# A change to a kernel

A Trainium2 kernel in raw Bass. Each change is traced through the code before it is run; then its result is given, and at the end why.

## The inputs

From the reference program:

~~~python
kernel_name = 'mk_decoder_preln_d1_seqx_r8_8033e1'
~~~

The reference program's inputs, by name, type and shape:

~~~text
x: float32 [8, 256, 128]
ctx_1024: float32 [8, 1601, 128]
fside_BxS2_0: float32 [8, 1601]
L0_attn_WQ_w: float32 [128, 128]
L0_attn_WQ_b: float32 [128]
L0_attn_WK_w: float32 [128, 128]
L0_attn_WK_b: float32 [128]
L0_attn_WV_w: float32 [128, 128]
L0_attn_WV_b: float32 [128]
L0_attn_Wo_w: float32 [128, 128]
L0_attn_Wo_b: float32 [128]
L0_xattn_wq: float32 [128, 128]
L0_xattn_bq: float32 [128]
L0_xattn_wk: float32 [128, 128]
L0_xattn_bk: float32 [128]
L0_xattn_wv: float32 [128, 128]
L0_xattn_bv: float32 [128]
L0_xattn_wo: float32 [128, 128]
L0_xattn_bo: float32 [128]
L0_ffn_gate_w: float32 [8, 128]
L0_ffn_w_gate: float32 [8, 128, 256]
L0_ffn_w_up: float32 [8, 128, 256]
L0_ffn_w_down: float32 [8, 256, 128]
~~~

## The kernel

This version passes the check below. Parts that the changes do not touch are left out, as marked.

~~~python
from contextlib import ExitStack
import numpy as np
import concourse.bass as bass
from concourse import mybir
F32 = mybir.dt.float32
BF16 = mybir.dt.bfloat16
F32R = mybir.dt.float32r
ALU = mybir.AluOpType
ACT = mybir.ActivationFunctionType
AX = mybir.AxisListType
B, T, D, H = 8, 256, 128, 16
DK = D // H
S2 = 1601
E, F = 8, 256
N = B * T
P = 128
NT = N // P
TT = T // P
EPS = 1e-5
SCALE = DK ** -0.5
MASKED = -1e30
G = 4
GJ = 2 * G
KT = -(-S2 // P)
# ... lines 25 to 33 left out
Q_PART = [1, 1, 2, 2, 3, 1]
NPROD = len(K_PART)
PROWS = NPROD * DK
MP = 3
KROWS = MP + PROWS
HALF = P // 2
LOG_SHIFT = 20
CK = 512
NC = N // CK
CT = CK // P
def sems(nc, ctx, names):
    return [ctx.enter_context(nc.semaphore(n)) for n in names.split()]
class Context:
    STORES = NPROD + 1
    LOG_STEPS = 6
    def __init__(self, nc, ctx):
        def sb(name, shape, dt=F32):
            return ctx.enter_context(nc.sbuf_tensor("c_" + name, shape, dt))
        self.wk, self.wv, self.bk, self.bv = sb("wk", [D, D]), sb("wv", [D, D]), sb("bk", [D, 1]), sb("bv", [P, D])
        self.cx = [sb(f"ctx{i}", [D, S2]) for i in range(2)]
        self.keys, self.rest = sb("keys", [D, S2]), sb("rest", [D, S2])
# ... lines 55 to 63 left out
        self.ctx_in, self.stored = [in0, in1], [st0, st1]
    def load(self, sp, io, b, i):
        src = io["ctxT"][:, b * S2:(b + 1) * S2] if isinstance(b, int) else \
            io["ctxT"][:, bass.ds(b * S2, S2)]
        sp.dma_start(self.cx[i][:], src).then_inc(self.ctx_in[i], 16)
    def load_first(self, sp, io):
        for dst, src in ((self.wk, io["xwk"]), (self.bk, io["xbk"]), (self.wv, io["xwv"]),
                         (self.bv, io["xbv"])):
# ... lines 72 to 76 left out
        one = slice(b, b + 1) if isinstance(b, int) else bass.ds(b, 1)
        ready = {1: self.first, 2: self.second, 3: self.third}
# ... lines 79 to 85 left out
    def store_log(self, sp, scr):
        sp.wait_ge(self.log_steps, self.LOG_STEPS)
        for j in range(MP):
            sp.dma_start(scr["lw"][:, j, :, :],
                         self.lp[j][:].unsqueeze(1).broadcast_to([B, 2, S2]))\
              .then_inc(self.stored_log, 16)
# ... lines 92 to 163 left out
    def __init__(self, nc, ctx, tag, kb, qb):
        self.kb, self.qb = kb, qb
        self.stored = sems(nc, ctx, f"{tag}_stored0 {tag}_stored1")
        self.filled = ctx.enter_context(nc.semaphore(f"{tag}_filled"))
        self.loaded = sems(nc, ctx, " ".join(f"{tag}_load_in{i}" for i in range(len(kb))))
        self.fills = 2 * len(kb)
# ... lines 170 to 173 left out
def store_parts(sp, operands, early, late, stored, ready=((None, 0),) * 3):
    o = slice(early, N) if late else slice(0, early)
    for which, (sem, value) in enumerate(ready):
        if sem is not None:
            sp.wait_ge(sem, value)
        for dst, part, parts in operands:
# ... lines 180 to 182 left out
def load_self_operands(sp, scr, stacks, b, s):
    toks = slice(b * T, (b + 1) * T) if isinstance(b, int) else bass.ds(b * T, T)
    sp.dma_start(stacks.kb[s][0:2 * PROWS, :, :],
                 scr["ks_self"][:, :, :, toks].rearrange("e r n t -> (e r) n t")).then_inc(stacks.loaded[s], 16)
    for par in range(2):
        sp.dma_start(stacks.qb[s][PROWS * par:PROWS * (par + 1), par, :, :],
                     scr["qs_self"][DK * par:DK * (par + 1), :, :, toks].rearrange("d r n t -> (d r) n t"))\
          .then_inc(stacks.loaded[s], 16)
def load_cross_keys(sp, scr, stacks, b, g):
    one = slice(b, b + 1) if isinstance(b, int) else bass.ds(b, 1)
    for par in range(2):
        sp.dma_start(stacks.kb[g][HALF * par:HALF * par + PROWS, :, :],
                     scr["ks"][one, DK * par:DK * (par + 1), :, 2 * g:2 * g + 2, :]
# ... lines 196 to 201 stand in the diff
        self.mv = ctx.enter_context(nc.sbuf_tensor(tag + "meanvar", [P, NT, 2], F32))
        self.rs = ctx.enter_context(nc.sbuf_tensor(tag + "rstd", [P, NT, 2], F32))
        self.eps = ctx.enter_context(nc.sbuf_tensor(tag + "eps", [P, 1], F32))
        self.counted, self.stats, self.rooted, self.ready, self.turned, self.out = sems(
            nc, ctx, " ".join(tag + n for n in "counted_s stats_s rooted_s ready_s turned_s out_s".split()))
def norm_stats(dve, nm, x, b):
    for n in range(TT):
        t = slice(TT * b + n, TT * b + n + 1) if isinstance(b, int) else bass.ds(b * TT + n, 1)
        dve.bn_stats(nm.st[:, t, :].rearrange("p t s -> p (t s)"),
                     x[:, t, :].rearrange("p t d -> p (t d)")).then_inc(nm.counted, 1)
def norm_aggregate(dve, nm, tiles):
    if tiles[0] == 0:
        dve.memset(nm.eps[:], EPS).then_inc(nm.stats, 1)
    dve.wait_ge(nm.counted, tiles[-1] + 1)
    for t in tiles:
        dve.bn_aggr(nm.mv[:, t, :], nm.st[:, t, :]).then_inc(nm.stats, 1)
EARLY_TILES, LAST_TILES = range(NT - TT), range(NT - TT, NT)
def norm_vector(dve, nm, x, xn, roots):
    dve.wait_ge(nm.rooted, roots)
    dve.reciprocal(nm.rs[:, :, 1], nm.rs[:, :, 0]).then_inc(nm.rooted, 1)
    dve.wait_ge(nm.rooted, roots + 1)
    for t in range(NT):
        dve.tensor_scalar(xn[:, t, :], x[:, t, :], nm.mv[:, t, 0:1], nm.rs[:, t, 1:2],
                          ALU.subtract, ALU.mult).then_inc(nm.ready, 1)
def norm_scalar_root(act, nm, tiles):
    act.wait_ge(nm.stats, 1 + tiles[-1] + 1)
    o = slice(tiles[0], tiles[-1] + 1)
    act.activation(nm.rs[:, o, 0], nm.mv[:, o, 1], ACT.Sqrt, bias=nm.eps[:]).then_inc(nm.rooted, 1)
def norm_scalar_out(act, nm, bank2, xnT, c):
    act.wait_ge(nm.turned, c + 1)
    act.copy(xnT[:, c * CK:(c + 1) * CK], bank2[c % 2]).then_inc(nm.out, 1)
def norm_tensor(pe, nm, xn, ident, bank2, c):
    pe.wait_ge(nm.ready, CT * (c + 1))
    if c >= 2:
        pe.wait_ge(nm.out, c - 1)
# ... lines 237 to 242 stand in the diff
        def sb(name, shape, dt=F32):
            return ctx.enter_context(nc.sbuf_tensor("p_" + name, shape, dt))
        names = ["q", "q_swap", "k", "k_swap"]
        w = {n: sb("w" + n, [D, D]) for n in names}
        bias = {n: sb("b" + n, [D, 1]) for n in names}
        wv, bv = sb("wv", [D, D]), sb("bv", [P, D])
        rot = {n: sb("rot" + n, [D, T]) for n in names}
        turned = [[sb(f"t{n}{i}", [D, CK]) for i in range(2)] for n in "qk"]
        part = [operands[0][1], operands[1][1]]
        rest = [sb(f"rest{n}", [D, CK]) for n in "qk"]
        mask32 = sb("mask32", [P, 2, P])
        nm = Norm(nc, ctx, "p_n_")
# ... lines 255 to 260 left out
        with nc.Block() as block:
# ... lines 262 to 338 left out
            def _(dve):
# ... lines 340 to 355 left out
                for c in range(NC):
# ... lines 357 to 373 left out
                    dve.tensor_tensor(
# ... lines 375 to 377 left out
                        .broadcast_to([P, CT, H, DK]), ALU.add).then_inc(drained, 1)
                    for i in range(2):
                        dve.wait_ge(first, 2 * c + i + 1)
                        if c:
# ... lines 382 to 392 stand in the diff
    pe.wait_ge(drained, use - 2)
    for n, t in enumerate(tiles):
        mm = pe.transpose(bank[:, n * P:(n + 1) * P], y[:, t, :], ident[:])
    mm.then_inc(filled, 1)
def tensor_output(pe, filled, drained, use, turned, tiles, bank, yT, wo):
    pe.wait_ge(drained, turned + 1)
    pe.wait_ge(drained, use - 2)
# ... lines 400 to 413 stand in the diff
                    bank[:, 0:len(tiles) * P].rearrange("p (t q) -> p t q", q=P)).then_inc(drained, 1)
def vector_output(dve, filled, drained, use, tiles, bank, x, b):
    n = len(tiles)
    part = x[:, TT * b + tiles[0]:TT * b + tiles[0] + n, :] if isinstance(b, int) else \
# ... lines 418 to 427 left out
def self_ring(u, first, last):
# ... lines 429 to 439 left out
    if u >= 5:
        jobs += [("context values", c) for c in ([0], [1, 2], [3])[u - 5]]
    if not last and u == 5:
        jobs.append(("maxima", 0))
# ... lines 444 to 455 stand in the diff
        kb, qb = stacks.kb, stacks.qb
# ... lines 457 to 459 left out
        nmax, nrest, zero = (sb(n, [P, 2, 2 * GJ]) for n in ("nmax", "nrest", "zero"))
        mparts = sb("mparts", [P, 2, MP, 2 * GJ], BF16)
        mrows = sb("mrows", [4 * MP * GJ, P], BF16)
        ub = [sb(f"u{i}", [P, T]) for i in range(2)]
        rec = [sb(f"rec{i}", [P, TT, 4]) for i in range(2)]
# ... lines 465 to 471 left out
        load_in = stacks.loaded
        values_in = sems(nc, ctx, "s_values_in0 s_values_in1")
        S = S4.rearrange("p (u c w) -> p u c w", u=2, c=2)
        MC = 2 * GJ * MP
        NL = 3
# ... lines 477 to 482 stand in the diff
                def load_values(b, s):
                    vsrc = v_all[:, TT * b:TT * (b + 1)] if isinstance(b, int) else \
                        v_all[:, bass.ds(b * TT, TT)]
                    sp.dma_start(vv[s][:].rearrange("p t h v -> p (t h v)"),
                                 vsrc.rearrange("p t h v -> p (t h v)")).then_inc(values_in[s], 16)
# ... lines 488 to 493 left out
                load_values(0, 0)
                store_parts(sp, operands, N // 2, 1, stacks.stored)
# ... lines 496 to 501 stand in the diff
                    if not first and not last:
                        sp.wait_ge(scored, SU * b)
                        load_self_operands(sp, scr, stacks, b + 1, 1 - s)
                        sp.wait_ge(valued, SU * b)
                        load_values(b + 1, 1 - s)
# ... lines 507 to 523 stand in the diff
                    par, qt, gj, cnt = self_banks()[a]
# ... lines 525 to 562 left out
                def batch(b, s, half, first, last):
                    n0, rb = b * SU, (SA + 1 + CH if first else SA + 1 + SRING - 3)
                    use, k = base(b, first), 0
                    for u in range(SU):
# ... lines 567 to 586 left out
                        for kind, a in self_ring(u, first, last):
# ... lines 588 to 594 left out
                            elif kind == "context keys":
                                context.tensor_keys(pe, filled, drained, use + k, ring[r], s, half, a)
# ... lines 597 to 606 stand in the diff
                            else:
                                tensor_output(pe, filled, drained, use + k, turned, a, ring[r],
                                              yT, wo)
                            k += 1
                        if u == 1:
                            pe.wait_ge(values_in[s], (half + 1) * 16)
                        if u > 0:
                            values(n0 + u - 1, u - 1, s, None if first and u == 1 else b * G + (u - 1) // 2)
# ... lines 615 to 625 stand in the diff
                    act.wait_ge(valued, gn * 2 + 2)
                    if wait:
                        act.wait_ge(normed, gn - 1)
                    act.copy(ub[group % 2][:], U[:, 0:T]).then_inc(evac, 1)
                def batch(b, s, half, first, last):
                    for u in range(SU):
# ... lines 632 to 643 left out
                        if u == 4:
# ... lines 645 to 651 stand in the diff
                    pool.wait_ge(drained, use)
                    pool.tensor_tensor(mparts[:, :, 0, :], nmax[:], zero[:], ALU.add).then_inc(msplit, 1)
# ... lines 654 to 661 left out
                pool.memset(zero[:], 0.0).then_inc(set_up, 1)
                pool.tensor_tensor(x[:], x[:], bo[:].unsqueeze(1).broadcast_to([P, NT, D]), ALU.add)\
                    .then_inc(biased, 1)
                pool.wait_ge(set_up, 1)
                split(0, SA)
# ... lines 667 to 684 stand in the diff
                    par, qt, gj, cnt = self_banks()[a]
# ... lines 686 to 703 left out
                def batch(b, s, half, first, last):
                    use, rb, k = base(b, first), (SA + 1 + CH if first else SA + 1 + SRING - 3), 0
                    for u in range(SU):
                        for kind, a in self_ring(u, first, last):
# ... lines 708 to 712 left out
                            elif kind == "context keys":
                                context.vector_keys(dve, filled, drained, use + k, ring[r], a, b, first)
# ... lines 715 to 814 stand in the diff
def cross_banks():
# ... lines 816 to 818 left out
    one, total = EARLY + 3 * KT, (G + 1) * XA
# ... lines 820 to 832 left out
    if kt in (5, 7) and g == 0 and not first:
# ... lines 834 to 837 left out
def cross_uses(first, last):
    return sum(len(cross_ring(g, kt, first, last)) for g in range(G) for kt in range(KT))
def over_batches(eng, batch):
    batch(0, True, False)
# ... lines 842 to 848 stand in the diff
            return ctx.enter_context(nc.sbuf_tensor("x_" + name, shape, dt))
        kb, qb = stacks.kb, stacks.qb
        vv = [sb(f"v{i}", [P, KT, 4, VW]) for i in range(G)]
# ... lines 852 to 854 left out
        nmax, nrest, zero = (sb(n, [P, 2, 2 * TT]) for n in ("nmax", "nrest", "zero"))
        mparts = sb("mparts", [P, 2, MP, 2 * TT], BF16)
        mrows = sb("mrows", [4 * MP * TT, P], BF16)
        ub = [sb(f"u{i}", [P, T]) for i in range(2)]
        rec = [sb(f"rec{i}", [P, TT, 4]) for i in range(2)]
        y = sb("y", [P, TT, D])
        yT = sb("yT", [D, TT, P])
        (w_in, set_up, filled, drained, maxed, scored, exped, valued, evac, normed, msplit) = sems(
# ... lines 863 to 872 stand in the diff
        assert UM % 3 == 0
# ... lines 874 to 877 left out
        AFTER = PRO + U0 + (B - 2) * UM + UL
# ... lines 879 to 919 stand in the diff
                                    maxima_rows(n, (g + 1) % G)
                                n = n + 1
                over_batches(sp, batch)
            @block.tensor
            def _(pe):
                def scores_rows(use, r, g, a, wait):
# ... lines 926 to 939 left out
                    mm.then_inc(filled, 1)
                def turn_maxima(use, r, groups):
                    pe.wait_ge(msplit, groups * 4)
                    pe.wait_ge(drained, use - 2)
# ... lines 944 to 951 stand in the diff
                    for par in range(2):
                        for j in range(2):
                            t = 2 * j + par
                            mm = pe.matmul(U[32 * t:32 * t + VW, 0:T], vv[g][0:m, kt, t, :],
# ... lines 956 to 979 left out
                def batch(b, first, last):
                    use, k = base(b, first), 0
                    for g in range(G):
                        for kt in range(KT):
# ... lines 984 to 988 left out
                            for kind, a in jobs:
# ... lines 990 to 992 left out
                                if a == 0:
                                    pe.wait_ge(load_in[(g + ahead) % G],
# ... lines 995 to 997 left out
                            if tail and u + 1 < UNITS:
# ... lines 999 to 1007 stand in the diff
                                    continue
                                elif kind == "maxima":
# ... lines 1010 to 1018 left out
                                else:
                                    tensor_output(pe, filled, drained, use + k, turned, a, ring[r],
                                                  yT, wo)
# ... lines 1022 to 1028 stand in the diff
                tensor_turn(pe, filled, drained, n, AFTER, range(TT), ring[n % 3], y, ident)
                tensor_output(pe, filled, drained, n + 1, n, range(TT), ring[(n + 1) % 3], yT, wo)
            @block.scalar
            def _(act):
# ... lines 1033 to 1138 left out
class Experts:
    def __init__(self, nc, ctx):
        def sb(name, shape):
            return ctx.enter_context(nc.sbuf_tensor("e_" + name, shape, F32))
        self.wr, self.rank = sb("wr", [D, E]), sb("rank", [P, E])
        self.wg, self.wu, self.wd = sb("wg", [D, E, F]), sb("wu", [D, E, F]), sb("wd", [P, E, FT, D])
        self.w_in, = sems(nc, ctx, "e_w_in")
    def load(self, sp, io):
        for dst, src in ((self.wr, io["wr"]), (self.rank, io["rank"]), (self.wg, io["wg"]),
                         (self.wu, io["wu"]), (self.wd, io["wd"])):
            sp.dma_start(dst[:], src).then_inc(self.w_in, 16)
    def self_stacks(self):
        keys = self.wd[:].rearrange("p e f d -> p (e f d)").bitcast(BF16)
        queries = [w[:].rearrange("p e f -> p (e f)").bitcast(BF16) for w in (self.wg, self.wu)]
        return ([keys[:, i * GJ * T:(i + 1) * GJ * T].rearrange("p (n t) -> p n t", n=GJ) for i in range(2)],
                [q[:, 0:2 * GJ * T].rearrange("p (c n t) -> p c n t", c=2, n=GJ) for q in queries])
def expert_stage(nc, io, banks, x, xn, xnT, ident, out, nm, experts):
    with ExitStack() as ctx:
        def sb(name, shape, dt=F32):
            return ctx.enter_context(nc.sbuf_tensor("e_" + name, shape, dt))
        wr, rank, wg, wu, wd, w_in = (experts.wr, experts.rank, experts.wg, experts.wu, experts.wd,
                                      experts.w_in)
# ... lines 1161 to 1182 left out
                def store(c):
                    sp.wait_ge(added, (c + 1) * E * CT)
                    dst = out[c * CK:(c + 1) * CK, :] if isinstance(c, int) else out[bass.ds(c * CK, CK), :]
                    sp.dma_start(dst.rearrange("(t p) d -> p t d", p=P), tiles(res, c))\
                      .then_inc(stored_out, 16)
# ... lines 1188 to 1228 left out
                def piece(c, first):
                    for e in range(E):
                        for f in range(FT):
                            hidden_units(c, FT * e + f, first)
                        if e > 0:
                            down(c, e - 1, first)
                        elif not first:
                            down(c - 1, E - 1, False)
# ... lines 1237 to 1257 left out
                def piece(c, first):
                    for k in range(HU):
                        act.wait_ge(up, 2 * (c * HU + k) + 1)
                        if not (first and k < 2):
                            act.wait_ge(hidden, c * HU + k - 1)
                        act.activation(act_out[k % 2][:], gate[k % 2], ACT.Silu).then_inc(silued, 1)
                        if first and k % FT == 0 and k // FT + AHEAD < E:
                            split_weights(k // FT + AHEAD)
# ... lines 1266 to 1360 left out
def decoder_layer(nc, io, out):
    with ExitStack() as ctx:
        def sb(name, shape, dt=F32):
            return ctx.enter_context(nc.sbuf_tensor(name, shape, dt))
        def scratch(name, shape, dt):
            return nc.dram_tensor(name, shape, dt, kind="Internal").ap()
        scr = {
# ... lines 1368 to 1372 left out
            "qs_self": scratch("scr_qs_self", [2 * DK, NPROD, GJ, N], BF16),
        }
        x, xn, xnT = sb("x", [P, NT, D]), sb("xn", [P, NT, D]), sb("xnT", [D, N])
# ... lines 1376 to 1382 stand in the diff
        ring = [ctx.enter_context(nc.psum_tensor(f"ring{i}", [P, 512], F32)) for i in range(3)]
# ... lines 1384 to 1390 stand in the diff
                [held.enter_context(nc.sbuf_tensor(f"x_q{i}", [P, 2, T], BF16)) for i in range(G)])
            lent = [k[:].rearrange("p j k -> p (j k)")[:, 0:N] for k in cross_stacks.kb] + \
# ... lines 1393 to 1408 stand in the diff
    perm = np.array([(4 * g + 2 * j + par) * DK + d
                     for par in range(2) for d in range(DK) for g in range(G) for j in range(2)])
# ... lines 1411 to 1447 left out
    arrays, io = {}, {}
# ... lines 1449 to 1451 left out
        io[name] = nc.dram_tensor(f"in_{name}", a.shape, mybir.dt.from_np(a.dtype),
                                  kind="ExternalInput").ap()
# ... lines 1454 to 1457 left out
~~~

## The check

Each version is built for the chip and then run in the instruction-level simulator with its race detector on. The run must end, and the outputs must be finite and agree with the reference within bounds. A version can fail by a data race, a semaphore race, a deadlock, NaN or inf, wrong values, a read of memory that it has not written, or a refusal by the build. The simulator fills memory that was never written with NaN and refuses most reads of bytes that still belong to an earlier tile.

## Change 1, to the kernel above

~~~diff
--- before.py
+++ after.py
@@ -196,6 +196,12 @@
                      .rearrange("o d r j k -> (o d r) j k")).then_inc(stacks.loaded[g], 16)
         sp.dma_start(stacks.kb[g][HALF * par + PROWS:HALF * par + KROWS, :, :],
                      scr["lw"][one].rearrange("o m j k -> (o m) j k")).then_inc(stacks.loaded[g], 16)
+def load_cross_queries(sp, scr, stacks, b, g):
+    toks = slice(b * T, (b + 1) * T) if isinstance(b, int) else bass.ds(b * T, T)
+    for par in range(2):
+        sp.dma_start(stacks.qb[g][HALF * par:HALF * par + PROWS, :, :],
+                     scr["qs"][DK * par:DK * (par + 1), :, 2 * g:2 * g + 2, toks]
+                     .rearrange("d r n t -> (d r) n t")).then_inc(stacks.loaded[g], 16)
 class Norm:
     def __init__(self, nc, ctx, tag):
         self.st = ctx.enter_context(nc.sbuf_tensor(tag + "stats", [P, NT, 6], F32))
@@ -237,6 +243,81 @@
     for t in range(CT):
         mm = pe.transpose(bank2[c % 2][:, t * P:(t + 1) * P], xn[:, CT * c + t, :], ident[:])
     mm.then_inc(nm.turned, 1)
+class Queries:
+    def __init__(self, nc, ctx):
+        def sb(name, shape, dt=F32):
+            return ctx.enter_context(nc.sbuf_tensor("q_" + name, shape, dt))
+        self.w, self.b, self.sb, self.bo = sb("w", [D, D]), sb("b", [D, 1]), sb("sb", [D, 1]), sb("bo", [P, D])
+        self.st, self.mv, self.rs = sb("stats", [P, TT, 6]), sb("meanvar", [P, TT, 2]), sb("rstd", [P, TT])
+        self.xn, self.xnT = sb("xn", [P, TT, D]), sb("xnT", [D, T])
+        self.whole, self.rest, self.zero = sb("whole", [D, T]), sb("rest", [D, T]), sb("zero", [D, T])
+        self.part = [sb(f"part{j}", [D, T], BF16) for j in range(3)]
+        (self.w_in, self.scaled, self.counted, self.stats, self.seen, self.rooted, self.ready,
+         self.cleared, self.split, self.biased) = sems(
+            nc, ctx, "q_w_in q_scaled q_counted q_stats q_seen q_rooted q_ready q_cleared q_split q_biased")
+    def tile(self, x, c, n):
+        t = slice(TT * c + n, TT * c + n + 1) if isinstance(c, int) else bass.ds(c * TT + n, 1)
+        return x[:, t, :].rearrange("p t d -> p (t d)")
+    def load(self, sp, io):
+        for dst, src in ((self.w, io["xwq"]), (self.b, io["xbq"]), (self.bo, io["xbo"])):
+            sp.dma_start(dst[:], src).then_inc(self.w_in, 16)
+    def store(self, sp, scr, stored, c):
+        toks = slice(c * T, (c + 1) * T) if isinstance(c, int) else bass.ds(c * T, T)
+        sp.wait_ge(self.split, c * 4 + 4)
+        for r in range(NPROD):
+            sp.dma_start(scr["qs"][:, r, :, toks], self.part[Q_PART[r] - 1][:]).then_inc(stored, 16)
+    def vector_scale(self, dve):
+        dve.wait_ge(self.w_in, 48)
+        dve.tensor_scalar(self.sb[:], self.b[:], SCALE, None, ALU.mult).then_inc(self.scaled, 1)
+        dve.wait_ge(self.scaled, 1)
+    def vector_stats(self, dve, x, c):
+        for n in range(TT):
+            dve.bn_stats(self.st[:, n, :], self.tile(x, c, n)).then_inc(self.counted, 1)
+        dve.wait_ge(self.counted, c * TT + TT)
+        for n in range(TT):
+            dve.bn_aggr(self.mv[:, n, :], self.st[:, n, :]).then_inc(self.stats, 1)
+    def vector_norm(self, dve, x, c):
+        dve.wait_ge(self.rooted, c + 1)
+        for n in range(TT):
+            dve.tensor_scalar(self.xn[:, n, :], self.tile(x, c, n), self.mv[:, n, 0:1], self.rs[:, n:n + 1],
+                              ALU.subtract, ALU.mult).then_inc(self.ready, 1)
+    def vector_turned(self, dve, bank):
+        return dve.tensor_copy(self.xnT[:], bank[:, T:2 * T])
+    def vector_whole(self, dve, bank, c):
+        if not isinstance(c, int) or c > 0:
+            dve.wait_ge(self.split, c * 4)
+        return dve.tensor_scalar(self.whole[:], bank[:, T:2 * T], SCALE, self.sb[:], ALU.mult, ALU.add)
+    def tensor_turn(self, pe, bank, c, ident):
+        pe.wait_ge(self.ready, c * TT + TT)
+        for n in range(TT):
+            mm = pe.transpose(bank[:, T + n * P:T + (n + 1) * P], self.xn[:, n, :], ident[:])
+        return mm
+    def tensor_project(self, pe, drained, turned, bank):
+        pe.wait_ge(drained, turned + 1)
+        return pe.matmul(bank[:, T:2 * T], self.w[:], self.xnT[:], start=True, stop=True)
+    def pool_clear(self, pool):
+        pool.memset(self.zero[:], 0.0).then_inc(self.cleared, 1)
+    def pool_root(self, pool, c):
+        pool.wait_ge(self.stats, c * TT + TT)
+        pool.sem_inc(self.seen, 1)
+        pool.tensor_scalar(self.rs[:], self.mv[:, :, 1], EPS, -0.5, ALU.add, ALU.pow).then_inc(self.rooted, 1)
+    def pool_split(self, pool, drained, use, stored, c):
+        if not isinstance(c, int) or c > 0:
+            pool.wait_ge(stored, c * (16 * NPROD))
+        pool.wait_ge(drained, use + 1)
+        pool.tensor_tensor(self.part[0][:], self.whole[:], self.zero[:], ALU.add).then_inc(self.split, 1)
+        pool.wait_ge(self.split, c * 4 + 1)
+        pool.tensor_tensor(self.rest[:], self.whole[:], self.part[0][:], ALU.subtract).then_inc(self.split, 1)
+        pool.wait_ge(self.split, c * 4 + 2)
+        pool.tensor_tensor(self.part[1][:], self.rest[:], self.zero[:], ALU.add).then_inc(self.split, 1)
+        pool.wait_ge(self.split, c * 4 + 3)
+        pool.tensor_tensor(self.part[2][:], self.rest[:], self.part[1][:], ALU.subtract).then_inc(self.split, 1)
+    def pool_bias(self, pool, x, c):
+        tiles = x[:, TT * c:TT * (c + 1), :] if isinstance(c, int) else x[:, bass.ds(c * TT, TT), :]
+        pool.wait_ge(self.ready, c * TT + TT)
+        pool.sem_inc(self.seen, 1)
+        pool.tensor_tensor(tiles, tiles, self.bo[:].unsqueeze(1).broadcast_to([P, TT, D]), ALU.add)\
+            .then_inc(self.biased, 1)
 def self_projection_stage(nc, io, scr, banks, x, xn, xnT, v_all, bo, U, stacks, operands, mask,
                           ident, identb, context):
     with ExitStack() as ctx:
@@ -382,11 +463,13 @@
                             dve.wait_ge(third, 2 * (c - 1) + i + 1)
                         dve.tensor_tensor(rest[i][:], turned[i][0][:], part[i][0][:, o], ALU.subtract)\
                            .then_inc(rest_s, 1)
-def tensor_sums(pe, filled, evac, drained, use, bank, u, groups, ident):
+def tensor_sums(pe, filled, evac, drained, use, bank, u, groups, ident, beside=None):
     pe.wait_ge(evac, groups)
     pe.wait_ge(drained, use - 2)
     for t in range(TT):
         mm = pe.transpose(bank[:, t * P:(t + 1) * P], u[:, t * P:(t + 1) * P], ident[:])
+    if beside is not None:
+        mm = beside(bank)
     mm.then_inc(filled, 1)
 def tensor_turn(pe, filled, drained, use, last_sums, tiles, bank, y, ident):
     pe.wait_ge(drained, last_sums + 1)
@@ -400,14 +483,16 @@
     for n, t in enumerate(tiles):
         mm = pe.matmul(bank[:, n * D:(n + 1) * D], yT[:, t, :], wo[:], start=True, stop=True)
     mm.then_inc(filled, 1)
-def vector_sums(dve, filled, normed, drained, use, group, g, bank, rec, y):
+def vector_sums(dve, filled, normed, drained, use, group, g, bank, rec, y, beside=None):
     sums = bank[:, 0:TT * P].rearrange("p (q h c) -> p q h c", q=TT, h=4)
     dve.wait_ge(filled, use + 1)
     dve.reciprocal(rec[:], sums[:, :, :, DK]).then_inc(normed, 1)
     dve.wait_ge(normed, group + 1)
-    dve.tensor_tensor(y[:, :, 4 * DK * g:4 * DK * (g + 1)].rearrange("p q (h d) -> p q h d", h=4),
-                      sums[:, :, :, 0:DK], rec[:].unsqueeze(3).broadcast_to([P, TT, 4, DK]),
-                      ALU.mult).then_inc(drained, 1)
+    ins = dve.tensor_tensor(y[:, :, 4 * DK * g:4 * DK * (g + 1)].rearrange("p q (h d) -> p q h d", h=4),
+                            sums[:, :, :, 0:DK], rec[:].unsqueeze(3).broadcast_to([P, TT, 4, DK]), ALU.mult)
+    if beside is not None:
+        ins = beside(bank)
+    ins.then_inc(drained, 1)
 def vector_turn(dve, filled, drained, use, tiles, bank, yT):
     dve.wait_ge(filled, use + 1)
     dve.tensor_copy(yT[:, tiles[0]:tiles[-1] + 1, :],
@@ -444,12 +529,16 @@
     return jobs
 def over_pairs(eng, batch):
     batch(0, 0, 0, True, False)
-    with eng.Fori(0, B // 2 - 1) as i:
-        batch(i * 2 + 1, 1, i, False, False)
+    batch(1, 1, 0, False, False)
+    with eng.Fori(0, B // 2 - 2) as i:
         batch(i * 2 + 2, 0, i + 1, False, False)
+        batch(i * 2 + 3, 1, i + 1, False, False)
+    batch(B - 2, 0, B // 2 - 1, False, False)
     batch(B - 1, 1, B // 2 - 1, False, True)
+def third_on(b):
+    return not isinstance(b, int) or b >= 2
 def self_attention_stage(nc, io, scr, ring, S4, U, x, v_all, bo, stacks, operands, mask, next_stacks,
-                         ident, identb, context, next_norm):
+                         ident, identb, context, queries):
     with ExitStack() as ctx:
         def sb(name, shape, dt=F32):
             return ctx.enter_context(nc.sbuf_tensor("s_" + name, shape, dt))
@@ -477,6 +566,8 @@
         def base(b, first):
             return SA + 1 + CH if first else (b - 1) * SRING + SA + 1 + SRING - 3
         AFTER = base(B - 1, False) + SRING - SA - 1
+        TURNED = 6
+        q_stored = next_stacks.stored[0]
         with nc.Block() as block:
             @block.sync
             def _(sp):
@@ -496,6 +587,7 @@
                 load_self_operands(sp, scr, stacks, 1, 1)
                 load_values(1, 1)
                 sp.dma_start(wo[:], io["swo"]).then_inc(wo_in, 16)
+                queries.load(sp, io)
                 maxima_rows(SA, 0)
                 sp.wait_ge(stacks.stored[1], 16 * 2 * NPROD)
                 def batch(b, s, half, first, last):
@@ -507,17 +599,28 @@
                         context.load(sp, io, b + 1, 1 - s)
                     if not first:
                         context.store(sp, scr, b - 1, 1 - s, drained, base(b, False))
+                    if isinstance(b, int) and b == 1:
+                        context.store_log(sp, scr)
                     if last:
-                        context.store_log(sp, scr)
                         sp.wait_ge(next_stacks.filled, next_stacks.fills)
+                        sp.wait_ge(context.stored[0], 2 * 16 * context.STORES)
+                        sp.wait_ge(context.stored_log, 16 * MP)
+                        sp.wait_ge(q_stored, 16 * NPROD * (B - 3))
+                        for g in range(G):
+                            load_cross_keys(sp, scr, next_stacks, 0, g)
+                            load_cross_queries(sp, scr, next_stacks, 0, g)
                     n = base(b, first)
                     for u in range(SU):
                         for kind, a in self_ring(u, first, last):
                             if kind == "maxima":
                                 maxima_rows(n, 1 - s)
                             n = n + 1
+                    if third_on(b):
+                        queries.store(sp, scr, q_stored, b - 2)
                 over_pairs(sp, batch)
                 context.store(sp, scr, B - 1, 1, drained, AFTER)
+                for c in (B - 2, B - 1):
+                    queries.store(sp, scr, q_stored, c)
             @block.tensor
             def _(pe):
                 def scores_rows(use, r, s, a, wait):
@@ -597,10 +700,17 @@
                             elif kind == "context values":
                                 context.tensor_values(pe, filled, drained, use + k, ring[r], s, a)
                             elif kind == "sums":
+                                beside = None
                                 if u == 1:
                                     last_sums = use + k
+                                    if third_on(b):
+                                        def beside(bank, use=use + k):
+                                            return queries.tensor_project(pe, drained, use - TURNED, bank)
+                                elif u == 7 and not first:
+                                    def beside(bank):
+                                        return queries.tensor_turn(pe, bank, b - 1, ident)
                                 tensor_sums(pe, filled, evac, drained, use + k, ring[r], ub[a % 2],
-                                            b * G + a + 1 - (G if u == 1 else 0), ident)
+                                            b * G + a + 1 - (G if u == 1 else 0), ident, beside)
                             elif kind == "turn":
                                 turned = use + k
                                 tensor_turn(pe, filled, drained, use + k, last_sums, a, ring[r], y, ident)
@@ -615,11 +725,15 @@
                 pe.wait_ge(wo_in, 16)
                 over_pairs(pe, batch)
                 values(B * SU - 1, SU - 1, 1, None)
-                tensor_sums(pe, filled, evac, drained, AFTER, ring[AFTER % 3],
-                            ub[(G - 1) % 2], B * G, ident)
+                tensor_sums(pe, filled, evac, drained, AFTER, ring[AFTER % 3], ub[(G - 1) % 2], B * G, ident,
+                            lambda bank: queries.tensor_project(pe, drained, AFTER - 2, bank))
                 n = AFTER + 1
                 tensor_turn(pe, filled, drained, n, AFTER, range(TT), ring[n % 3], y, ident)
                 tensor_output(pe, filled, drained, n + 1, n, range(TT), ring[(n + 1) % 3], yT, wo)
+                pe.wait_ge(drained, n)
+                queries.tensor_turn(pe, ring[(n + 2) % 3], B - 1, ident).then_inc(filled, 1)
+                pe.wait_ge(drained, n + 1)
+                queries.tensor_project(pe, drained, n + 2, ring[(n + 3) % 3]).then_inc(filled, 1)
             @block.scalar
             def _(act):
                 def evacuate(group, gn, wait):
@@ -645,7 +759,6 @@
                             context.scalar_second(act, s, b)
                 over_pairs(act, batch)
                 evacuate(G - 1, B * G - 1, True)
-                norm_scalar_root(act, next_norm, EARLY_TILES)
             @block.gpsimd
             def _(pool):
                 def split(b, use):
@@ -667,18 +780,32 @@
                 for half in range(2):
                     pool.wait_ge(stacks.stored[half], 16 * 2 * NPROD)
                 next_stacks.fill(pool, range(G - 1), 1.0)
+                queries.pool_clear(pool)
+                pool.wait_ge(queries.cleared, 1)
                 def batch(b, s, half, first, last):
                     context.pool_rest(pool, s, b, first)
                     n = base(b, first)
                     for u in range(SU):
                         for kind, a in self_ring(u, first, last):
+                            if kind == "sums" and u == 1:
+                                projected = n
                             n = n + 1
                             if kind == "scores" and a == SA - 1:
                                 split(b + 1, n)
                     if first:
                         next_stacks.fill(pool, [G - 1], 1.0)
+                    else:
+                        queries.pool_root(pool, b - 1)
+                    if third_on(b):
+                        queries.pool_split(pool, drained, projected, q_stored, b - 2)
                     context.pool_third(pool, s, b)
+                    if not first:
+                        queries.pool_bias(pool, x, b - 1)
                 over_pairs(pool, batch)
+                queries.pool_split(pool, drained, AFTER, q_stored, B - 2)
+                queries.pool_root(pool, B - 1)
+                queries.pool_split(pool, drained, AFTER + 4, q_stored, B - 1)
+                queries.pool_bias(pool, x, B - 1)
             @block.vector
             def _(dve):
                 def row_max(use, r, a):
@@ -715,100 +842,42 @@
                             elif kind == "context values":
                                 context.vector_values(dve, filled, drained, use + k, ring[r], s, half, a)
                             elif kind == "sums":
+                                beside = None
+                                if u == 1 and third_on(b):
+                                    def beside(bank):
+                                        return queries.vector_whole(dve, bank, b - 2)
+                                elif u == 7 and not first:
+                                    def beside(bank):
+                                        return queries.vector_turned(dve, bank)
                                 vector_sums(dve, filled, normed, drained, use + k,
-                                            b * G + a - (G if u == 1 else 0), a, ring[r], rec[a % 2], y)
+                                            b * G + a - (G if u == 1 else 0), a, ring[r], rec[a % 2], y,
+                                            beside)
                             elif kind == "turn":
                                 vector_turn(dve, filled, drained, use + k, a, ring[r], yT)
                             else:
                                 vector_output(dve, filled, drained, use + k, a, ring[r], x, b - 1)
                                 done = use + k + 1
                             k += 1
+                        if u == 5 and not first:
+                            dve.wait_ge(drained, done)
+                            queries.vector_stats(dve, x, b - 1)
                         if u == 6 and not first:
-                            dve.wait_ge(drained, done)
-                            norm_stats(dve, next_norm, x, b - 1)
-                            if last:
-                                norm_aggregate(dve, next_norm, EARLY_TILES)
+                            queries.vector_norm(dve, x, b - 1)
                 dve.wait_ge(biased, 1)
+                queries.vector_scale(dve)
                 over_pairs(dve, batch)
                 vector_sums(dve, filled, normed, drained, AFTER, B * G - 1, G - 1, ring[AFTER % 3],
-                            rec[(G - 1) % 2], y)
+                            rec[(G - 1) % 2], y, lambda bank: queries.vector_whole(dve, bank, B - 2))
                 n = AFTER + 1
                 vector_turn(dve, filled, drained, n, range(TT), ring[n % 3], yT)
                 vector_output(dve, filled, drained, n + 1, range(TT), ring[(n + 1) % 3], x, B - 1)
                 dve.wait_ge(drained, n + 2)
-                norm_stats(dve, next_norm, x, B - 1)
-def query_stage(nc, io, scr, banks, x, xn, xnT, stacks, operands, ident, nm, context):
-    with ExitStack() as ctx:
-        def sb(name, shape, dt=F32):
-            return ctx.enter_context(nc.sbuf_tensor("q_" + name, shape, dt))
-        w, bias, sbias, bo = sb("w", [D, D]), sb("b", [D, 1]), sb("sb", [D, 1]), sb("bo", [P, D])
-        whole = sb("whole", [D, N])
-        part = operands[0][1]
-        rest = [sb(f"rest{i}", [D, CK]) for i in range(NC)]
-        def piece(c):
-            return slice(c * CK, (c + 1) * CK)
-        (w_in, scaled, proj, first, whole_s, rest_s, second, third, biased) = sems(
-            nc, ctx, "q_w_in q_scaled q_proj q_first q_whole q_rest q_second q_third q_biased")
-        with nc.Block() as block:
-            @block.sync
-            def _(sp):
-                for dst, src in ((w, io["xwq"]), (bias, io["xbq"]), (bo, io["xbo"])):
-                    sp.dma_start(dst[:], src).then_inc(w_in, 16)
-                sp.wait_ge(context.stored[0], 2 * 16 * context.STORES)
-                sp.wait_ge(context.stored_log, 16 * MP)
-                for g in range(G):
-                    load_cross_keys(sp, scr, stacks, 0, g)
-                store_parts(sp, operands, CK, 0, stacks.stored, [(n, 1) for n in (first, second, third)])
-            @block.tensor
-            def _(pe):
-                norm_tensor(pe, nm, xn, ident, banks[5:7], 0)
-                for c in range(NC):
-                    if c + 1 < NC:
-                        norm_tensor(pe, nm, xn, ident, banks[5:7], c + 1)
-                    if c == 0:
-                        pe.wait_ge(w_in, 48)
-                    pe.wait_ge(nm.out, c + 1)
-                    pe.matmul(banks[c], w[:], xnT[:, c * CK:(c + 1) * CK],
-                              start=True, stop=True).then_inc(proj, 1)
-            @block.scalar
-            def _(act):
-                norm_scalar_root(act, nm, LAST_TILES)
-                norm_scalar_out(act, nm, banks[5:7], xnT, 0)
-                for c in range(NC + 1):
-                    if c + 1 < NC:
-                        norm_scalar_out(act, nm, banks[5:7], xnT, c + 1)
-                    if c < NC:
-                        act.wait_ge(whole_s, c + 1)
-                        act.copy(part[0][:, piece(c)], whole[:, piece(c)]).then_inc(first, 1)
-                    if c > 0:
-                        act.wait_ge(rest_s, c)
-                        act.copy(part[1][:, piece(c - 1)], rest[c - 1][:]).then_inc(second, 1)
-            @block.gpsimd
-            def _(pool):
-                pool.wait_ge(nm.ready, NT)
-                pool.wait_ge(w_in, 48)
-                pool.tensor_tensor(x[:], x[:], bo[:].unsqueeze(1).broadcast_to([P, NT, D]), ALU.add)\
-                    .then_inc(biased, 1)
-            @block.vector
-            def _(dve):
-                norm_aggregate(dve, nm, LAST_TILES)
-                norm_vector(dve, nm, x, xn, 2)
-                dve.wait_ge(w_in, 48)
-                dve.tensor_scalar(sbias[:], bias[:], SCALE, None, ALU.mult).then_inc(scaled, 1)
-                dve.wait_ge(scaled, 1)
-                for c in range(NC + 2):
-                    if c < NC:
-                        dve.wait_ge(proj, c + 1)
-                        dve.tensor_scalar(whole[:, piece(c)], banks[c], SCALE, sbias[:], ALU.mult, ALU.add)\
-                           .then_inc(whole_s, 1)
-                    if 0 < c <= NC:
-                        dve.wait_ge(first, c)
-                        dve.tensor_tensor(rest[c - 1][:], whole[:, piece(c - 1)],
-                                          part[0][:, piece(c - 1)], ALU.subtract).then_inc(rest_s, 1)
-                    if c > 1:
-                        dve.wait_ge(second, c - 1)
-                        dve.tensor_tensor(part[2][:, piece(c - 2)], rest[c - 2][:],
-                                          part[1][:, piece(c - 2)], ALU.subtract).then_inc(third, 1)
+                queries.vector_stats(dve, x, B - 1)
+                queries.vector_norm(dve, x, B - 1)
+                dve.wait_ge(filled, n + 3)
+                queries.vector_turned(dve, ring[(n + 2) % 3]).then_inc(drained, 1)
+                dve.wait_ge(filled, n + 4)
+                queries.vector_whole(dve, ring[(n + 3) % 3], B - 1).then_inc(drained, 1)
 XA = 2 * 2 * TT * RC + 2
 NG = B * G
 EARLY = 8
@@ -842,7 +911,7 @@
     with eng.Fori(1, B - 1) as b:
         batch(b, False, False)
     batch(B - 1, False, True)
-def cross_attention_stage(nc, io, scr, ring, S4, U, x, stacks, operands, ident, identb, context, next_norm,
+def cross_attention_stage(nc, io, scr, ring, S4, U, x, stacks, ident, identb, context, next_norm,
                           experts):
     with ExitStack() as ctx:
         def sb(name, shape, dt=F32):
@@ -863,10 +932,11 @@
             nc, ctx, "x_w_in x_set_up x_ring_filled x_ring_drained x_maxed x_scored x_exped x_valued "
                      "x_evac x_normed x_msplit")
         m_in = sems(nc, ctx, "x_max_in0 x_max_in1 x_max_in2 x_max_in3")
+        values_in = sems(nc, ctx, "x_values_in0 x_values_in1 x_values_in2 x_values_in3")
         load_in = stacks.loaded
         S = S4.rearrange("p (u c w) -> p u c w", u=2, c=2)
         MC = 2 * TT * MP
-        NL = 7
+        NL = 6
         UNITS = G * KT
         PRO = XA + 1 + EARLY
         U0, UM, UL = cross_uses(True, False), cross_uses(False, False), cross_uses(False, True)
@@ -879,41 +949,33 @@
         with nc.Block() as block:
             @block.sync
             def _(sp):
-                for i in range(2):
-                    sp.wait_ge(context.stored[i], 16 * context.STORES * (B // 2 + 1))
-                sp.wait_ge(context.stored_log, 16 * MP)
-                def load(b, g):
+                def load_values(b, g):
                     one = slice(b, b + 1) if isinstance(b, int) else bass.ds(b, 1)
-                    toks = slice(b * T, (b + 1) * T) if isinstance(b, int) else bass.ds(b * T, T)
-                    for par in range(2):
-                        sp.dma_start(qb[g][HALF * par:HALF * par + PROWS, :, :],
-                                     scr["qs"][DK * par:DK * (par + 1), :, 2 * g:2 * g + 2, toks]
-                                     .rearrange("d r n t -> (d r) n t"))\
-                          .then_inc(load_in[g], 16)
                     sp.dma_start(vv[g][:].rearrange("p t h v -> p (t h v)"),
                                  scr["v"][one, :, g * KT * 4 * VW:(g + 1) * KT * 4 * VW]
-                                 .rearrange("o p v -> (o p) v")).then_inc(load_in[g], 16)
+                                 .rearrange("o p v -> (o p) v")).then_inc(values_in[g], 16)
                 def maxima_rows(use, g):
                     sp.wait_ge(drained, use + 1)
                     for par in range(2):
                         row = HALF * par + KROWS
                         sp.dma_start(qb[g][row:row + MP, :, :].rearrange("p j q -> p (j q)"),
                                      mrows[MC * par:MC * (par + 1), :]).then_inc(m_in[g], 16)
-                sp.wait_ge(stacks.stored[0], 16 * NPROD)
                 for g in range(G):
-                    load(0, g)
-                store_parts(sp, operands, CK, 1, stacks.stored)
+                    load_values(0, g)
                 sp.dma_start(wo[:], io["xwo"]).then_inc(w_in, 16)
                 maxima_rows(XA, 0)
                 experts.load(sp, io)
-                sp.wait_ge(stacks.stored[1], 16 * NPROD)
+                for i in range(2):
+                    sp.wait_ge(context.stored[i], 16 * context.STORES * (B // 2 + 1))
+                sp.wait_ge(stacks.stored[0], 16 * NPROD * B)
                 def batch(b, first, last):
                     n = base(b, first)
                     for g in range(G):
                         if not (first and g == 0) and not (last and g > 0):
                             sp.wait_ge(valued, b * UNITS + g * KT)
                             load_cross_keys(sp, scr, stacks, b if g == 0 else b + 1, (g - 1) % G)
-                            load(b if g == 0 else b + 1, (g - 1) % G)
+                            load_cross_queries(sp, scr, stacks, b if g == 0 else b + 1, (g - 1) % G)
+                            load_values(b if g == 0 else b + 1, (g - 1) % G)
                         for kt in range(KT):
                             for kind, a in cross_ring(g, kt, first, last):
                                 if kind == "maxima":
@@ -944,8 +1006,10 @@
                     pe.transpose(ring[r][:].bitcast(BF16)[0:2 * MC, 0:P],
                                  mparts[:].rearrange("p c m n -> p (c m n)"), identb[:])\
                       .then_inc(filled, 1)
-                def values(n, g, kt, groups):
+                def values(n, g, kt, groups, b):
                     pe.wait_ge(exped, n + 1)
+                    if kt == 0:
+                        pe.wait_ge(values_in[g], (b + 1) * 16)
                     if kt == 0 and groups is not None:
                         pe.wait_ge(evac, groups)
                     m = P if kt < KT - 1 else LAST
@@ -999,9 +1063,9 @@
                                 scores_columns(b, u + 1, first)
                             if u > 0:
                                 pg, pk = divmod(u - 1, KT)
-                                values(b * UNITS + u - 1, pg, pk, None if first and pg == 0 else b * G + pg)
+                                values(b * UNITS + u - 1, pg, pk, None if first and pg == 0 else b * G + pg, b)
                             elif not first:
-                                values(b * UNITS - 1, G - 1, KT - 1, None)
+                                values(b * UNITS - 1, G - 1, KT - 1, None, b - 1)
                             for kind, a in jobs:
                                 r = (start_bank(first) + k) % 3
                                 if kind == "scores":
@@ -1022,7 +1086,7 @@
                                 k += 1
                 pe.wait_ge(w_in, 16)
                 over_batches(pe, batch)
-                values(B * UNITS - 1, G - 1, KT - 1, None)
+                values(B * UNITS - 1, G - 1, KT - 1, None, B - 1)
                 tensor_sums(pe, filled, evac, drained, AFTER, ring[AFTER % 3],
                             ub[(G - 1) % 2], NG, ident)
                 n = AFTER + 1
@@ -1376,7 +1440,7 @@
         mask = sb("mask", [P, 2, 4, P], BF16)
         ident, identb = sb("ident", [P, P]), sb("identb", [P, P], BF16)
         v_all, bo = sb("v_all", [P, NT, H, VW]), sb("self_bo", [P, D])
-        query_norm, expert_norm = Norm(nc, ctx, "q_n_"), Norm(nc, ctx, "e_n_")
+        expert_norm = Norm(nc, ctx, "e_n_")
         experts = Experts(nc, ctx)
         self_stacks = Stacks(nc, ctx, "s", *experts.self_stacks())
         S4 = ctx.enter_context(nc.psum_tensor("S4", [P, 4 * 512], F32))
@@ -1384,7 +1448,7 @@
         U = ctx.enter_context(nc.psum_tensor("U", [P, 512], F32))
         banks = [S4[:, 512 * i:512 * (i + 1)] for i in range(4)] + [r[:] for r in ring] + [U[:]]
         with ExitStack() as held:
-            context = Context(nc, held)
+            context, queries = Context(nc, held), Queries(nc, held)
             cross_stacks = Stacks(
                 nc, held, "x",
                 [held.enter_context(nc.sbuf_tensor(f"x_k{i}", [P, 2, S2], BF16)) for i in range(G)],
@@ -1393,16 +1457,12 @@
                    [k[:].bitcast(BF16)[:, 0:N] for k in (context.keys, context.rest)]
             self_operands = [(scr["qs_self"], [lent[0], lent[1], lent[4]], Q_PART),
                              (scr["ks_self"], [lent[2], lent[3], lent[5]], K_PART)]
-            v_lent = v_all[:].rearrange("p t h v -> p (t h v)").bitcast(BF16)
-            query_operands = [(scr["qs"], [v_lent[:, 0:N], v_lent[:, N:2 * N], lent[4]], Q_PART)]
             self_projection_stage(nc, io, scr, banks, x, xn, xnT, v_all, bo, U[:], self_stacks,
                                   self_operands, mask, ident, identb, context)
             self_attention_stage(nc, io, scr, ring, S4[:], U, x, v_all, bo, self_stacks, self_operands,
-                                 mask, cross_stacks, ident, identb, context, query_norm)
-            query_stage(nc, io, scr, banks, x, xn, xnT, cross_stacks, query_operands, ident, query_norm,
-                        context)
-            cross_attention_stage(nc, io, scr, ring, S4[:], U, x, cross_stacks, query_operands, ident,
-                                  identb, context, expert_norm, experts)
+                                 mask, cross_stacks, ident, identb, context, queries)
+            cross_attention_stage(nc, io, scr, ring, S4[:], U, x, cross_stacks, ident, identb, context,
+                                  expert_norm, experts)
         expert_stage(nc, io, banks, x, xn, xnT, ident, out, expert_norm, experts)
 def _layouts(a):
     c = np.ascontiguousarray
~~~

### Trace

1. Hunks in order.
- `load_cross_queries`: DMA from `scr["qs"]` into `qb[g]`, two per group, on `loaded[g]`.
- `Queries`: ten semaphores; SBUF for weights, stats, xn, xnT, whole, rest, zero and three bf16 parts.
- `tensor_sums`/`vector_sums`: optional `beside` work in ring columns 256:512; the increment moves to the last instruction.
- `over_pairs`: batches 0 and 1 straight, Fori over B//2-2=2 trips, then 6 and 7 straight.
- Self stage sync: weight loads, early `store_log`, cross loads in the last batch, query stores.
- Self stage PE, ACT, Pool, DVE: per-batch norm, turn, project, split, bias; `norm_scalar_root` is dropped.
- `query_stage` is removed.
- Cross stage: `values_in`, NL 7→6, waits moved.
- Top level: `Queries` lives in `held`; `query_norm` and `query_operands` go.

2. Batch order. The trips give 2,3 and 4,5. Parity s and half: batch 1 is (1,0), 2 is (0,1), 3 is (1,1), 6 is (0,3), 7 is (1,3). `pe.wait_ge(values_in[s], (half + 1) * 16)` asks 16 for batch 1, 32 for batch 2 and 64 for batch 6. Each equals the loads made on that parity. It closes.

3. Norm of tile pair c=b-1. DVE at u==5 waits `drained, done`, then `bn_stats` raises `counted` to 2c+2 before `bn_aggr`. Pool `pool_root` waits `stats` 2c+2 and increments `rooted` to c+1; `vector_norm` waits for exactly that. For c=0 the values are 2, 2, 1; for c=3 they are 8, 8, 4; for c=7 they are 16, 16, 8. Can `mv` be overwritten under Pool? `bn_aggr` of c+1 follows DVE's wait on `rooted` c+1, so no. Can `rs` be overwritten under DVE? `pool_bias(c)` waits `ready` 2c+2 before Pool reaches `pool_root(c+1)`, in the loop and in the tail. It closes.

4. Is `done` set by u==5? It formerly was required by u==6 only. The turn and output jobs stand in the omitted part of `self_ring`, so the last output's u is unseen. The printed lines show neither failure nor proof here.

5. Turn. At u==7 PE waits `ready` 2c+2 and transposes two [128,128] tiles to columns 256:512. The sums occupy 0:256, so one 2 KiB bank holds both. DVE copies with `vector_turned`, and that copy carries `drained`. Is `y` then ordered for `tensor_turn`? The multiply into `y` precedes the copy on DVE. The Trainium skill's PSUM page calls the Vector queue strict FIFO, and its Vector page says a next op normally starts after the pipe empties. That page warns about a consumer on DVE itself reading too early; here the consumer is PE, behind the later instruction's completion increment. The DVE copy reads the PSUM bank, not `y`. No overlap is found.

6. Project. In batch b>=2 at u==1, PE waits `drained >= use - 6 + 1`, meant to be batch b-1's u==7 sums. In the tail it uses AFTER-2. The tail value implies exactly one job after the u==7 sums, matching one `context values` job `[3]` at u==7. The 6 needs four further jobs before the next u==1 sums, and those stand in the omitted lines. Batch b-1 is never the first batch when b>=2, so one constant can serve for every b. The xnT overwrite by c is safe, since DVE saw `filled` of the projection of c-1 at u==1.

7. Whole and split. `vector_whole(c)` waits `split >= 4c`; Pool reads `whole` in splits 1 and 2 of c-1, so the overwrite is ordered. `pool_split(c)` waits `stored >= 96c` at NPROD=6 (the length of `Q_PART`), all stores of c-1. Sync cannot have issued stores of c then, because `queries.store` waits `split` 4c+4. No mixed increments can satisfy that wait. For c=0 as an expression the waits are on 0, which is harmless. `rest` and `zero` are Pool's own, with explicit waits between each pair.

8. Deadlock by the middle trip, b=4. Pool runs `pool_rest`, `split(5)`, `pool_root(3)`, `pool_split(2)`, `pool_third(4)`, `pool_bias(3)`. `split(5)` needs the next batch's scores, which precede the maxima appended at u==5. DVE then does stats, and PE issues u==6 jobs without needing `ready`. Root follows, DVE norms after its u==6 jobs, and PE's u==7 turn proceeds. `pool_split(2)` needs stores of c=1, issued by sync at the end of batch 3. Those need only Pool's batch 3 split. No cycle arises among printed lines; `pool_third` is delayed, while its consumer `context.store` comes a batch later.

9. Tail, n=AFTER+1. PE waits `drained` n, bank (n+2)%3, whose former use was n-1. It then waits n+1 for bank (n+3)%3, formerly use n, and inside `tensor_project` waits n+3. DVE waits `filled` n+3 and n+4, matching uses n+2 and n+3. Pool's last split waits AFTER+5 = n+4, the final `drained`. DVE's last `vector_whole` needs split 28; Pool gives it after stores of c=5, made at the end of batch 7. Pool's c=7 then needs stores of c=6, which sync issues after split 28. All are satisfiable.

10. New operands. Pool touches only SBUF: `mv`, `rs`, `whole`, parts and x. PSUM is read by DVE only. Weights: DVE waits `w_in` 48 in `vector_scale` before any `ready` or `drained` that leads PE to `w` or Pool to `bo`. `scr["qs"][:, r, :, toks]` has 16×8 rows of 256, equal in order to the 128 partitions.

11. Early cross loads in batch 7. Sync waits `filled`, then `context.stored[0]` 2*16*STORES, then the log, then `16 * NPROD * (B - 3)`: stores of c=0..4, exactly those issued by the end of batch 6. Batch 0's queries are covered. `fill` of group G-1 ran in batch 0. `store_log` at b==1 needs six `log_steps`, whose incrementers are omitted; no printed line puts them later.

12. Cross stage. Each group receives four key and two query DMAs, hence NL=6; values count one each on `values_in[g]`. At kt==0 `values` waits (b+1)*16. In batch 0, g==1 loads batch 1 group 0; batch 1's g==0 loads its group 3; both are after `valued`. The trailing call has kt=12, which takes no new wait. `load_values(0, g)` without a fresh wait relies on sync's batch 7 wait for batch 0's context. Later loads follow the full context wait and `16 * NPROD * B`.

13. Space. `Queries` adds w 512, bo 512, b and sb 8, stats 72, xn and xnT 2048, whole/rest/zero 3072, parts 1536, in all 7760 B; `query_norm` returned 644 B. The stage total cannot be formed with tiles omitted. Semaphores live in `held` grow by ten less six, with four more in the cross stage.

14. Weighing. No printed line shows a fault. The riskiest new access is PE's read of `xnT` in the projection, closed by `pe.wait_ge(drained, turned + 1)` if 6 is the true distance. Remaining doubts are that constant, `done` at u==5, `log_steps` and SBUF space. The forecast is a pass.

Verdict before the run: it passes the check (chance of passing: 77 in 100).

### Result

The version was refused by the build.

~~~text
AssertionError: tensor_scalar on nc.gpsimd: op0=add and op1=pow must each be one of bypass, add, subtract, mult, max, min, is_equal, is_gt, is_ge, is_le, is_lt, the Pool engine's TENSOR_SCALAR op set (neuron-cc: NCC_IXCG966 "Instruction engine check failed (Pool)"; a bit-vector op pair is a Vector-engine-only form there, NCC_IBIR766). not_equal and the bit-vector ops run on nc.vector.tensor_scalar; divide, pow, mod and abs_max on neither engine's tensor_scalar
  line 804, in _: over_pairs(pool, batch)
  line 532, in over_pairs: batch(1, 1, 0, False, False)
  line 798, in batch: queries.pool_root(pool, b - 1)
  line 303, in pool_root: pool.tensor_scalar(self.rs[:], self.mv[:, :, 1], EPS, -0.5, ALU.add, ALU.pow).then_inc(self.rooted, 1)
~~~

## Trying a fix

The message says Pool's `tensor_scalar` takes neither `pow` in `op1`, nor does the Vector form. Change 1's `pool_root` asks for `ALU.add, ALU.pow` with `EPS, -0.5`. Line 303 is met first from `batch(1, 1, 0, False, False)`, because batch 0 skips it. The tail call for `B - 1` has the same slip. A repair has to supply 1/sqrt(var + EPS) from legal operations. The old norm's pair serves: `ACT.Sqrt`, then `dve.reciprocal`, with `rooted` rising twice per c and waits at 2c+1 and 2c+2. Stats come after DVE's u==5 jobs and the norm after its u==6 jobs, so ACT takes the root at the end of its u==6 pass. The bias tile is set before any `stats` increment.

~~~diff
--- before.py
+++ after.py
@@ -249,5 +249,6 @@
             return ctx.enter_context(nc.sbuf_tensor("q_" + name, shape, dt))
         self.w, self.b, self.sb, self.bo = sb("w", [D, D]), sb("b", [D, 1]), sb("sb", [D, 1]), sb("bo", [P, D])
-        self.st, self.mv, self.rs = sb("stats", [P, TT, 6]), sb("meanvar", [P, TT, 2]), sb("rstd", [P, TT])
+        self.st, self.mv, self.rs = sb("stats", [P, TT, 6]), sb("meanvar", [P, TT, 2]), sb("rstd", [P, TT, 2])
+        self.eps = sb("eps", [P, 1])
         self.xn, self.xnT = sb("xn", [P, TT, D]), sb("xnT", [D, T])
         self.whole, self.rest, self.zero = sb("whole", [D, T]), sb("rest", [D, T]), sb("zero", [D, T])
@@ -269,6 +270,7 @@
     def vector_scale(self, dve):
         dve.wait_ge(self.w_in, 48)
+        dve.memset(self.eps[:], EPS).then_inc(self.scaled, 1)
         dve.tensor_scalar(self.sb[:], self.b[:], SCALE, None, ALU.mult).then_inc(self.scaled, 1)
-        dve.wait_ge(self.scaled, 1)
+        dve.wait_ge(self.scaled, 2)
     def vector_stats(self, dve, x, c):
         for n in range(TT):
@@ -278,7 +280,9 @@
             dve.bn_aggr(self.mv[:, n, :], self.st[:, n, :]).then_inc(self.stats, 1)
     def vector_norm(self, dve, x, c):
-        dve.wait_ge(self.rooted, c + 1)
+        dve.wait_ge(self.rooted, c * 2 + 1)
+        dve.reciprocal(self.rs[:, :, 1], self.rs[:, :, 0]).then_inc(self.rooted, 1)
+        dve.wait_ge(self.rooted, c * 2 + 2)
         for n in range(TT):
-            dve.tensor_scalar(self.xn[:, n, :], self.tile(x, c, n), self.mv[:, n, 0:1], self.rs[:, n:n + 1],
+            dve.tensor_scalar(self.xn[:, n, :], self.tile(x, c, n), self.mv[:, n, 0:1], self.rs[:, n, 1:2],
                               ALU.subtract, ALU.mult).then_inc(self.ready, 1)
     def vector_turned(self, dve, bank):
@@ -298,8 +302,7 @@
     def pool_clear(self, pool):
         pool.memset(self.zero[:], 0.0).then_inc(self.cleared, 1)
-    def pool_root(self, pool, c):
-        pool.wait_ge(self.stats, c * TT + TT)
-        pool.sem_inc(self.seen, 1)
-        pool.tensor_scalar(self.rs[:], self.mv[:, :, 1], EPS, -0.5, ALU.add, ALU.pow).then_inc(self.rooted, 1)
+    def scalar_root(self, act, c):
+        act.wait_ge(self.stats, c * TT + TT)
+        act.activation(self.rs[:, :, 0], self.mv[:, :, 1], ACT.Sqrt, bias=self.eps[:]).then_inc(self.rooted, 1)
     def pool_split(self, pool, drained, use, stored, c):
         if not isinstance(c, int) or c > 0:
@@ -758,6 +761,9 @@
                         if u == 4:
                             context.scalar_second(act, s, b)
+                        if u == 6 and not first:
+                            queries.scalar_root(act, b - 1)
                 over_pairs(act, batch)
                 evacuate(G - 1, B * G - 1, True)
+                queries.scalar_root(act, B - 1)
             @block.gpsimd
             def _(pool):
@@ -795,6 +801,4 @@
                     if first:
                         next_stacks.fill(pool, [G - 1], 1.0)
-                    else:
-                        queries.pool_root(pool, b - 1)
                     if third_on(b):
                         queries.pool_split(pool, drained, projected, q_stored, b - 2)
@@ -804,5 +808,4 @@
                 over_pairs(pool, batch)
                 queries.pool_split(pool, drained, AFTER, q_stored, B - 2)
-                queries.pool_root(pool, B - 1)
                 queries.pool_split(pool, drained, AFTER + 4, q_stored, B - 1)
                 queries.pool_bias(pool, x, B - 1)
~~~

No `pow` remains in the printed code, and both engine operations were used by the passing version. ACT at the end of u==6 needs only DVE's u==5 work, and DVE meets the root after its u==6 jobs, so no cycle is likely. The tiles grow by 12 bytes of data. The build stopped early, so the distance `TURNED = 6`, `done` at u==5, and space or race faults from change 1 may still show; they weigh more than the new wait. Chance of passing: 66 in 100.

The patched version was refused by the build.

~~~text
AssertionError: ran out of SBUF while allocating tensor x_yT (dt.float32[128, 2, 128]); need 1024B, have 160B (base=229184, top=229344)
  line 1518, in kernel: decoder_layer(nc, io, out)
  line 1467, in decoder_layer: cross_attention_stage(nc, io, scr, ring, S4[:], U, x, cross_stacks, ident, identb, context,
  line 933, in cross_attention_stage: yT = sb("yT", [D, TT, P])
  line 921, in sb: return ctx.enter_context(nc.sbuf_tensor("x_" + name, shape, dt))
~~~

### A second try, on top of the first

The `pow` refusal is gone; a second fault that it hid now shows. The message says `x_yT` needs 1024B where 160B remain, a shortage of 864B. Change 1 creates `Queries(nc, held)`, and `held` lasts through the cross stage, although that stage names no `queries` tile. Per partition they hold 7772B: 6236B of weights, statistics, `xn`, `xnT`, `whole`, `rest`, `zero` and `eps`, and 1536B in `part`. The first try added only 12B. A repair can end the 6236B before `cross_attention_stage`. The stores of the last `part` values may still run then, since Sync waits for `16 * NPROD * B` only in the cross stage. So `part` stays in `held`, allocated first, and the rest gets an inner `ExitStack` around both self stages.

~~~diff
--- before.py
+++ after.py
@@ -253,5 +253,4 @@
         self.xn, self.xnT = sb("xn", [P, TT, D]), sb("xnT", [D, T])
         self.whole, self.rest, self.zero = sb("whole", [D, T]), sb("rest", [D, T]), sb("zero", [D, T])
-        self.part = [sb(f"part{j}", [D, T], BF16) for j in range(3)]
         (self.w_in, self.scaled, self.counted, self.stats, self.seen, self.rooted, self.ready,
          self.cleared, self.split, self.biased) = sems(
@@ -1452,5 +1451,6 @@
         banks = [S4[:, 512 * i:512 * (i + 1)] for i in range(4)] + [r[:] for r in ring] + [U[:]]
         with ExitStack() as held:
-            context, queries = Context(nc, held), Queries(nc, held)
+            context = Context(nc, held)
+            query_part = [held.enter_context(nc.sbuf_tensor(f"q_part{j}", [D, T], BF16)) for j in range(3)]
             cross_stacks = Stacks(
                 nc, held, "x",
@@ -1461,8 +1461,11 @@
             self_operands = [(scr["qs_self"], [lent[0], lent[1], lent[4]], Q_PART),
                              (scr["ks_self"], [lent[2], lent[3], lent[5]], K_PART)]
-            self_projection_stage(nc, io, scr, banks, x, xn, xnT, v_all, bo, U[:], self_stacks,
-                                  self_operands, mask, ident, identb, context)
-            self_attention_stage(nc, io, scr, ring, S4[:], U, x, v_all, bo, self_stacks, self_operands,
-                                 mask, cross_stacks, ident, identb, context, queries)
+            with ExitStack() as own:
+                queries = Queries(nc, own)
+                queries.part = query_part
+                self_projection_stage(nc, io, scr, banks, x, xn, xnT, v_all, bo, U[:], self_stacks,
+                                      self_operands, mask, ident, identb, context)
+                self_attention_stage(nc, io, scr, ring, S4[:], U, x, v_all, bo, self_stacks, self_operands,
+                                     mask, cross_stacks, ident, identb, context, queries)
             cross_attention_stage(nc, io, scr, ring, S4[:], U, x, cross_stacks, ident, identb, context,
                                   expert_norm, experts)
~~~

The cross stage regains 6236B against a shortage of 864B, and no tile allocation is printed after `yT` there. The self stages keep their total, which already fitted. Reuse of the freed bytes follows the end of a block, as between other stages, and the only transfers still in flight read `part`, which stays held. The simulator has not run yet, so `TURNED = 6`, `done` at u==5 or a race may still fail. Chance of passing: 68 in 100.

The patched version passed the check.

The run confirms the patch: it cures both build faults, and the whole version passes, though it was not run on a chip. It does not test single hunks alone. The change loses a part: the root leaves Pool for ACT, and DVE gains a reciprocal and a wait. Placing the root at the end of ACT's u==6 pass rested on left-out lines. The second try called the transfers that read `part` the only ones still in flight. The self stage has no wait for the counts of the last two `context.store` calls or of batch 0's cross key and query loads either. They use tiles of `Context` and `cross_stacks`, which also stay in `held`, so the freed bytes are not theirs. The printed code shows no further place to mend.

## Why change 1 failed

The deciding rule comes from the build: an ALU op must belong to the set of the instruction form on the engine that issues it. Shapes, slots and semaphore values play no part in this refusal. Before the change, `norm_scalar_root` and `norm_vector` kept to permitted operations: a `Sqrt` on ACT, then a reciprocal on DVE.

The first refusal hid a second fault. Its rule is that the tiles of every open `ExitStack` count together against the partition. Before the change, the query weights, biases, `whole` and `rest` belonged to `query_stage` and ended with it, ahead of the cross stage, and the query parts were lent from `v_all` and `context.keys`. The change moved them into `held`, whose tiles are still allocated when the cross stage makes its own. A tile may be given up at a stage's end if no transfer can still read or write it, or if every new use of its bytes waits for that transfer.

On a chip. The build refuses this version, so no program exists and nothing reaches a chip.

The trace in hindsight. Step 10 stopped short. Under "New operands" it says "Pool touches only SBUF: `mv`, `rs`, `whole`, parts and x." That is true and settles the memory, but it leaves the operation untested. Step 3 visited `pool_root` and followed only `stats` and `rooted`; it never quoted `ALU.add, ALU.pow`. Step 14's "No printed line shows a fault" is false: the printed line in `pool_root` shows one.

Step 13 came near the second fault. It counted the tiles and called the stage total unknowable with tiles omitted, and step 14 kept SBUF space as a doubt. It did not ask which stage holds these tiles without using them; the printed top level shows that the cross stage does.

Step 5 holds. It leans on strict FIFO and on the later instruction's completion increment to order the write of `y` before PE's read; where the Trainium skill's VectorE page says that the DRAIN is not a data-visibility fence, it warns about a consumer on DVE itself. The patched version leaves `vector_sums` as it was, with the increment on the `beside` instruction, and it passed the simulator.

Recounted, 7760 B and 644 B in step 13, the stores of c=0..4 that `16 * NPROD * (B - 3)`, which is 480, covers in step 11, and split 28 in step 9 all hold.

To carry over. When a change adds a compute instruction with ALU ops, on `nc.gpsimd` or another engine, check each ALU op against the set allowed for that instruction form on that engine, besides the operands' memory. When it moves tiles to a longer-lived scope, add them to each later stage that the scope spans, and give back those that no later stage or transfer uses.
